# Splitting first- and second-choice row dispatch, spreading the second-choice scatters and the padding stores into the expert-tile phase, and pacing the first slot loads

A Trainium2 kernel in raw Bass, reviewed for correctness before it was run.

## The reference

~~~python
import numpy as np
import jax
import jax.numpy as jnp
def _softmax(x, axis=-1):
    return jax.nn.softmax(x, axis=axis)
def _gelu(x):
    return jax.nn.gelu(x, approximate=True)
def _silu(x):
    return jax.nn.silu(x)
def _sigmoid(x):
    return jax.nn.sigmoid(x)
def _layernorm(x, axis=-1, eps=1e-05):
    m = jnp.mean(x, axis=axis, keepdims=True)
    v = jnp.var(x, axis=axis, keepdims=True)
    return (x - m) / jnp.sqrt(v + eps)
def _scatter_add(tgt, idx, src, axis=0):
    return tgt.at[idx].add(src)
def _segment_sum(src, seg, n):
    return jax.ops.segment_sum(src, seg, n)
kernel_name = 'mk_adj_ffn_d1_adj_r2_e6e06a'
def setup_inputs(seed: int=0):
    np.random.seed(seed)
    _w = jnp.asarray
    def _rec_inputs():
        import jax
        import jax.numpy as jnp
        _gk = jax.random.key(seed)
        x = -0.0002928 + 1 * jax.random.normal(jax.random.fold_in(_gk, 1), (128, 64, 128), jnp.float32)
        _a = jax.random.bernoulli(jax.random.fold_in(_gk, 2), 0.125, (128, 64, 64))
        _a = jnp.logical_or(_a, jnp.swapaxes(_a, -1, -2))
        _a = jnp.logical_or(_a, jnp.eye(64, dtype=bool))
        _af = _a.astype(jnp.float32)
        _af = _af * jax.random.uniform(jax.random.fold_in(_gk, 3), (128, 64, 64), jnp.float32, 0.05, 1)
        adj = _af
        return (x, adj)
    x, adj = _rec_inputs()
    def _L0_gnn_setup():
        import jax, jax.numpy as jnp
        import numpy as np
        B, N, D, H = (8, 1024, 128, 512)
        RMS_EPS = 1e-06
        def _rmsnorm(h, w, eps=RMS_EPS):
            var = jnp.mean(jnp.square(h), axis=-1, keepdims=True)
            return h * jax.lax.rsqrt(var + eps) * w
        key = jax.random.key(seed)
        ks = jax.random.split(key, 5)
        x = jax.random.normal(ks[0], (B, N, D), dtype=jnp.float32)
        adjacency = jax.random.uniform(ks[1], (B, N, N), dtype=jnp.float32)
        epsilon = jnp.zeros((), dtype=jnp.float32)
        W1 = jax.random.normal(ks[2], (D, H), dtype=jnp.float32) * (1.0 / np.sqrt(D))
        b1 = jnp.zeros((H,), dtype=jnp.float32)
        rms_weight = jnp.ones((H,), dtype=jnp.float32)
        W2 = jax.random.normal(ks[3], (H, D), dtype=jnp.float32) * (1.0 / np.sqrt(H))
        b2 = jnp.zeros((D,), dtype=jnp.float32)
        return {'x': x, 'adjacency': adjacency, 'epsilon': epsilon, 'W1': W1, 'b1': b1, 'rms_weight': rms_weight, 'W2': W2, 'b2': b2}
    _L0_gnn_all = _L0_gnn_setup()
    _L0_gnn_in = {k: v for k, v in _L0_gnn_all.items() if k in ('epsilon', 'W1', 'b1', 'rms_weight', 'W2', 'b2')}
    del _L0_gnn_all
    def _L0_ffn_setup():
        import jax, jax.numpy as jnp
        import numpy as np
        TOP_K = 2
        key = jax.random.key(seed)
        ks = jax.random.split(key, 4)
        B, L, D, H, E = (8, 2048, 128, 512, 8)
        s = 0.02
        return {'x': jax.random.normal(ks[0], (B, L, D), jnp.float32), 'Wg': jax.random.normal(ks[1], (D, E), jnp.float32) * s, 'bg': jnp.zeros((E,), jnp.float32), 'W1': jax.random.normal(ks[2], (E, D, H), jnp.float32) * s, 'b1': jnp.zeros((E, H), jnp.float32), 'W2': jax.random.normal(ks[3], (E, H, D), jnp.float32) * s, 'b2': jnp.zeros((E, D), jnp.float32)}
    _L0_ffn_all = _L0_ffn_setup()
    _L0_ffn_in = {k: v for k, v in _L0_ffn_all.items() if k in ('Wg', 'bg', 'W1', 'b1', 'W2', 'b2')}
    del _L0_ffn_all
    return {'x': x, 'adj': adj, 'L0_gnn_epsilon': _L0_gnn_in['epsilon'], 'L0_gnn_W1': _L0_gnn_in['W1'], 'L0_gnn_b1': _L0_gnn_in['b1'], 'L0_gnn_rms_weight': _L0_gnn_in['rms_weight'], 'L0_gnn_W2': _L0_gnn_in['W2'], 'L0_gnn_b2': _L0_gnn_in['b2'], 'L0_ffn_Wg': _L0_ffn_in['Wg'], 'L0_ffn_bg': _L0_ffn_in['bg'], 'L0_ffn_W1': _L0_ffn_in['W1'], 'L0_ffn_b1': _L0_ffn_in['b1'], 'L0_ffn_W2': _L0_ffn_in['W2'], 'L0_ffn_b2': _L0_ffn_in['b2']}
def reference(x, adj, L0_gnn_epsilon, L0_gnn_W1, L0_gnn_b1, L0_gnn_rms_weight, L0_gnn_W2, L0_gnn_b2, L0_ffn_Wg, L0_ffn_bg, L0_ffn_W1, L0_ffn_b1, L0_ffn_W2, L0_ffn_b2):
    import jax
    import jax.numpy as jnp
    def _L0_gnn_ref(x, adjacency, epsilon, W1, b1, rms_weight, W2, b2):
        import jax, jax.numpy as jnp
        import numpy as np
        B, N, D, H = (8, 1024, 128, 512)
        RMS_EPS = 1e-06
        def _rmsnorm(h, w, eps=RMS_EPS):
            var = jnp.mean(jnp.square(h), axis=-1, keepdims=True)
            return h * jax.lax.rsqrt(var + eps) * w
        neighbor_sum = jnp.einsum('bnm,bmd->bnd', adjacency, x)
        agg = epsilon * x + neighbor_sum
        h = jnp.einsum('bnd,dh->bnh', agg, W1) + b1
        h = jax.nn.silu(_rmsnorm(h, rms_weight))
        out = jnp.einsum('bnh,hd->bnd', h, W2) + b2
        return out
    def _L0_ffn_ref(x, Wg, bg, W1, b1, W2, b2):
        import jax, jax.numpy as jnp
        import numpy as np
        TOP_K = 2
        B, L, D = x.shape
        E = W1.shape[0]
        xf = x.reshape(-1, D)
        gate_logits = xf @ Wg + bg
        top_w, top_i = jax.lax.top_k(gate_logits, TOP_K)
        top_w = jax.nn.softmax(top_w, axis=-1)
        w_dense = jnp.sum(jax.nn.one_hot(top_i, E, dtype=xf.dtype) * top_w[..., None], axis=1)
        out = jnp.zeros_like(xf)
        for e in range(E):
            h = jax.nn.gelu(xf @ W1[e] + b1[e], approximate=False)
            out = out + w_dense[:, e:e + 1] * (h @ W2[e] + b2[e])
        return out.reshape(B, L, D)
    x = x + _L0_gnn_ref(_layernorm(x, axis=-1), adj, L0_gnn_epsilon, L0_gnn_W1, L0_gnn_b1, L0_gnn_rms_weight, L0_gnn_W2, L0_gnn_b2)
    x = x + _L0_ffn_ref(_layernorm(x, axis=-1), L0_ffn_Wg, L0_ffn_bg, L0_ffn_W1, L0_ffn_b1, L0_ffn_W2, L0_ffn_b2)
    return x
_drawn_inputs = setup_inputs
def setup_inputs(seed=0):
    import zlib
    import numpy as np
    out = dict(_drawn_inputs(seed))
    spreads = {'L0_gnn_b1': (0.0, 0.295),
     'L0_gnn_rms_weight': (1.0, 0.2),
     'L0_gnn_b2': (0.0, 0.1),
     'L0_ffn_bg': (0.0, 0.1),
     'L0_ffn_b1': (0.0, 0.566),
     'L0_ffn_b2': (0.0, 0.1)}
    factors = {}
    for name, (base, spread) in spreads.items():
        noise = np.random.default_rng([zlib.crc32(name.encode()), seed]).standard_normal(out[name].shape)
        drawn = base * np.exp(spread * noise) if base else spread * noise
        out[name] = jnp.asarray(drawn.astype(out[name].dtype))
    for name, factor in factors.items():
        out[name] = (out[name] * factor).astype(out[name].dtype)
    return out
~~~

## The kernel before

This version passed the check below.

Parts that the change does not touch are left out, as marked.

~~~python
from contextlib import ExitStack
import numpy as np
import concourse.bass as bass
from concourse import mybir
F32 = mybir.dt.float32
BF16 = mybir.dt.bfloat16
I32 = mybir.dt.int32
U32 = mybir.dt.uint32
ALU = mybir.AluOpType
ACT = mybir.ActivationFunctionType
AX = mybir.AxisListType
P = 128
JT = 4
GROUP = JT * P
SLOTS = 128
TOP_K = 2
RING = 16
BLOCKS = 4
LN_EPS = 1e-5
RMS_EPS = 1e-6
EARLY_GROUPS = 12
STATS_AT = {-4: (0,), -3: (1, 2), -2: (3, 4), -1: (5, 6), 0: (7, 8, 9), 1: (10, 11, 12), 2: (13, 14), 3: (15,)}
TOKEN, WEIGHT, MEAN, RSTD, X2 = 0, 1, 3, 4, 5
WID = X2 + P
class Chain:
    def __init__(self, engine, sem):
        self.engine, self.sem, self.n = engine, sem, 0
    def link(self, instruction):
        self.n += 1
        instruction.then_inc(self.sem, 1)
        self.engine.wait_ge(self.sem, self.n)
def moe_gnn(nc, x, x_t, adj_t, epsilon, g_w1, g_b1, vectors, g_w2, g_b2, f_wg, f_bg, f_w1, f_w2, f_b2, out):
    T, D = out.shape
    H = g_w1.shape[1]
    E = f_wg.shape[1]
    NODES = 64
    C = H // P
    G = T // GROUP
    KE = TOP_K * E
    ZW = P + E
    PAY = X2 + ZW
    REGION = T + SLOTS
    DUMMY = E * REGION
    TILES = (T + E * (SLOTS - 1)) // SLOTS
    NT = TOP_K * TILES
    EARLY = (EARLY_GROUPS * GROUP - E * (SLOTS - 1)) // SLOTS
    BLOCK = 2 * C * P + C + P
    OB1, OB2, OW2 = C * P, C * P + C, C * P + C + P
    NV = vectors.shape[0]
    GRW, GB2, FB1 = 0, C, C + 1
    XT_RING, ADJ_RING = 4, 8
    AHEAD = 4
    assert D == P and C == 4 and G > 8 and SLOTS == P
    with ExitStack() as ctx:
        def sb(name, shape, dt=F32):
            return ctx.enter_context(nc.sbuf_tensor(name, shape, dt))
        def sem(name):
            return ctx.enter_context(nc.semaphore(name))
        rows = [nc.dram_tensor(f"dispatched_rows{k}", (DUMMY + SLOTS, WID), F32).ap() for k in range(TOP_K)]
        ident = sb("ident", [P, P])
        eps_ident = sb("eps_ident", [P, P])
        ones = sb("ones", [P, P])
        ones_bf = sb("ones_bf", [P, P], BF16)
        before = sb("before", [P, P], BF16)
        neg_half = sb("neg_half", [P, JT])
        expert_no = sb("expert_no", [P, E])
        tile_no = sb("tile_no", [P, 1])
        region_base = sb("region_base", [P, KE])
        pad_rows = sb("pad_rows", [P, WID])
        eps_col = sb("eps_col", [P, 1])
        bg_all = sb("bg_all", [P, E])
        w1b = sb("w1b", [P, H])
        quad = sb("quad", [P, P])
        w2e = sb("w2e", [P, C, ZW])
        wg = sb("wg", [P, E])
        ident_wg = sb("ident_wg", [P, ZW])
        b2_rows = sb("b2_rows", [P, P])
        b2_all = sb("b2_all", [P, ZW])
        vec_rows = sb("vec_rows", [NV, P])
        vec_cols = sb("vec_cols", [P, NV])
        experts = sb("experts", [P, E * BLOCK])
        block_w = sb("block_w", [P, BLOCKS, OW2])
        spare = block_w[:].rearrange("p b w -> p (b w)")
# ... lines 84 to 101 left out
        hidden = sb("hidden", [P, C, GROUP])
        payload = sb("payload", [P, G * JT, PAY])
        scaled = sb("scaled", [P, JT, E])
        logits = sb("logits", [P, JT, E])
        top_vals = sb("top_vals", [P, JT, 8])
        top_idx = sb("top_idx", [P, JT, 8], U32)
        top_no = sb("top_no", [P, JT, TOP_K])
        gap = sb("gap", [P, G * JT])
        half_tanh = sb("half_tanh", [P, G * JT])
        chosen = sb("chosen", [P, 2, JT * KE], BF16)
        next_row = sb("next_row", [P, KE])
        row_cand = sb("row_cand", [P, JT, KE])
        row_f = sb("row_f", [P, JT * TOP_K])
        row_idx = sb("row_idx", [P, G, JT * TOP_K], I32)
        region_end = sb("region_end", [P, KE], I32)
        count_i = sb("count_i", [P, KE], I32)
        tiles_i = sb("tiles_i", [P, KE], I32)
        tiles_f = sb("tiles_f", [P, KE])
        zeros_e = sb("zeros_e", [P, E])
        tiles_cum = sb("tiles_cum", [P, KE])
        taken_cum = sb("taken_cum", [P, E])
        taken = sb("taken", [P, E])
        taken_step = sb("taken_step", [P, E])
        first_row = sb("first_row", [P, TOP_K])
        skip = sb("skip", [P, KE])
        passed = sb("passed", [P, KE])
        skipped = sb("skipped", [P, KE])
        tile_expert = sb("tile_expert", [P, TOP_K])
        tile_row = sb("tile_row", [P, TOP_K])
        over = sb("over", [P, TOP_K])
        early_expert = sb("early_expert", [P, 1], I32)
        early_row = sb("early_row", [P, 1], I32)
        expert_tab = sb("expert_tab", [P, TOP_K], I32)
        row_tab = sb("row_tab", [P, TOP_K], I32)
        slot_rows = sb("slot_rows", [P, RING, WID])
        slot_n = sb("slot_n", [P, AHEAD + 1, P])
        slot_t = sb("slot_t", [P, 2, SLOTS])
        gelu_t = sb("gelu_t", [P, 2, C, SLOTS])
        y_bias = sb("y_bias", [P, 2, P])
        y_out = sb("y_out", [P, RING, P])
        ps = ctx.enter_context(nc.psum_tensor("ps", [P, 8, 512], F32))
        H_BANKS, X2_BANK, AGG_BANK, QR_BANK, SM_BANK = 3, 3, 5, 6, 7
        MS, PR, TO = 0, 64, 192
        LAST_GATE, LAST_RANKS = 2, 4
        TURN_BANK, Y_BANK, FH_BANKS = 5, X2_BANK, 3
# ... lines 147 to 160 left out
        var1_ready = sem("var1_ready")
        rstd1_ready = sem("rstd1_ready")
        xn_ready = sem("xn_ready")
        adj_ready = sem("adj_ready")
        agg_done = sem("agg_done")
        agg_copied = sem("agg_copied")
        q_done = sem("q_done")
        prod_ready = sem("prod_ready")
        ms_done = sem("ms_done")
        ms_ready = sem("ms_ready")
        rrms_ready = sem("rrms_ready")
        spread_done = sem("spread_done")
        agg_r_ready = sem("agg_r_ready")
        h_done = sem("h_done")
        hidden_ready = sem("hidden_ready")
        l2_done = sem("l2_done")
        x2_ready = sem("x2_ready")
        ln2_chain = sem("ln2_chain")
        var2_ready = sem("var2_ready")
        rstd2_ready = sem("rstd2_ready")
        gate_chain = sem("gate_chain")
        gap_ready = sem("gap_ready")
        tanh_ready = sem("tanh_ready")
        chosen_ready = sem("chosen_ready")
        prefix_done = sem("prefix_done")
        prefix_used = sem("prefix_used")
        row_chain = sem("row_chain")
        rows_ready = sem("rows_ready")
        early_dispatched = sem("early_dispatched")
        late_dispatched = sem("late_dispatched")
        table_chain = sem("table_chain")
        ends_ready = sem("ends_ready")
        padded = sem("padded")
        early_table_ready = sem("early_table_ready")
        tables_ready = sem("tables_ready")
        slots_loaded = [sem(f"slots_loaded{r}") for r in range(RING)]
        slots_normed = sem("slots_normed")
        slots_turned = sem("slots_turned")
        slots_copied = sem("slots_copied")
        block_ready = sem("block_ready")
        fh_done = sem("fh_done")
        gelu_ready = sem("gelu_ready")
        y_done = sem("y_done")
        y_chain = sem("y_chain")
        y_ready = sem("y_ready")
        added = [sem(f"added{r}") for r in range(RING)]
        def live(g):
            return 0 <= g < G
        def after(engine, semaphore, value):
            if value >= 1:
                engine.wait_ge(semaphore, value)
        def cols(g):
            return slice(g * JT, (g + 1) * JT)
        def expert_of(engine, i):
            if i < EARLY:
                place = early_expert[i:i + 1, 0:1]
            elif i < TILES:
                place = expert_tab[i - EARLY:i - EARLY + 1, 0:1]
            else:
                place = expert_tab[i - TILES:i - TILES + 1, 1:2]
            return engine.value_load(place, min_val=0, max_val=(E - 1) * BLOCK)
        def row_of(engine, i):
            if i < EARLY:
                place = early_row[i:i + 1, 0:1]
            elif i < TILES:
                place = row_tab[i - EARLY:i - EARLY + 1, 0:1]
            else:
                place = row_tab[i - TILES:i - TILES + 1, 1:2]
            return engine.value_load(place, min_val=0, max_val=DUMMY)
        block = ctx.enter_context(nc.Block())
        @block.sync
        def _(sp):
            def load_x(g):
                sp.dma_start(xs[:, cols(g), :], x[:, cols(g), :]).then_inc(x_loaded[g], 16)
            def load_adj(g):
                sp.dma_start(adj_in[:, g % ADJ_RING, :, :], adj_t[:, cols(g), :]).then_inc(adj_loaded[g], 16)
            def load_xt(g):
                sp.dma_start(xs_t[:, g % XT_RING, :],
                             x_t[:, g * GROUP:(g + 1) * GROUP]).then_inc(xt_loaded[g], 16)
            load_x(0)
            load_adj(0)
            for g in range(1, G):
                load_x(g)
                if g < ADJ_RING:
                    load_adj(g)
                if g <= XT_RING:
                    load_xt(g - 1)
            for e in range(E):
                blk = experts[:, e * BLOCK:(e + 1) * BLOCK]
                sp.dma_start(blk[:, 0:H], f_w1[e]).then_inc(experts_loaded, 16)
                sp.dma_start(blk[:, OW2:BLOCK].rearrange("p (c d) -> p c d", c=C),
                             f_w2[e].rearrange("(c p) d -> p c d", p=P)).then_inc(experts_loaded, 16)
                sp.dma_start(blk[:, OB2:OB2 + P],
                             f_b2[e:e + 1, :].to_broadcast([P, P])).then_inc(experts_loaded, 16)
            for g in range(XT_RING, G):
                if g + XT_RING < G:
                    sp.wait_ge(adj_ready, g + XT_RING - ADJ_RING + 1)
                    load_adj(g + XT_RING)
                sp.wait_ge(l2_done, g - XT_RING + 1)
                load_xt(g)
            sp.wait_ge(pool_consts, 5)
            for k in range(TOP_K):
                sp.dma_start(rows[k][DUMMY:DUMMY + SLOTS, :], pad_rows[:]).then_inc(padded, 16)
            def pad(k):
                for e in range(E):
                    g = k * E + e
                    end = sp.value_load(region_end[0:1, g:g + 1], min_val=0, max_val=DUMMY - SLOTS)
                    sp.dma_start(rows[k][bass.ds(end, SLOTS), :], pad_rows[:]).then_inc(padded, 16)
            def load_slots(i):
                r = i % RING
                if i >= RING:
                    sp.wait_ge(added[r], 16 * (i // RING))
                first = row_of(sp, i)
                sp.dma_start(slot_rows[:, r, :],
                             rows[i // TILES][bass.ds(first, SLOTS), :]).then_inc(slots_loaded[r], 16)
            sp.wait_ge(early_table_ready, 1)
            sp.wait_ge(early_dispatched, 16 * JT * TOP_K * EARLY_GROUPS)
            for i in range(RING):
                load_slots(i)
            sp.wait_ge(ends_ready, 1)
            pad(0)
            for i in range(RING, EARLY):
                load_slots(i)
            pad(1)
            sp.wait_ge(tables_ready, 1)
            sp.wait_ge(padded, 16 * (KE + TOP_K))
            sp.wait_ge(late_dispatched, 16 * JT * TOP_K * (G - EARLY_GROUPS))
            for i in range(EARLY, NT):
                load_slots(i)
            for r in range(RING):
                sp.wait_ge(added[r], 16 * len(range(r, NT, RING)))
        @block.gpsimd
        def _(pool):
            pool.memset(ident[:], 0.0).then_inc(pool_consts, 1)
            pool.memset(ones[:], 1.0)
            pool.memset(neg_half[:], -0.5)
            pool.wait_ge(pool_consts, 1)
            pool.affine_select(out=ident[:], in_=ident[:], compare_op=ALU.not_equal, fill=1.0,
                               base=0, pattern=[[-1, P]], channel_multiplier=1).then_inc(pool_consts, 1)
            pool.memset(before[:], 0.0).then_inc(pool_consts, 1)
            pool.memset(ones_bf[:], 1.0)
            pool.memset(pad_rows[:], 0.0)
            pool.iota(expert_no[:], [[1, E]], base=0, channel_multiplier=0,
                      allow_small_or_imprecise_dtypes=True)
            pool.wait_ge(pool_consts, 3)
            pool.affine_select(out=before[:], in_=before[:], compare_op=ALU.is_ge, fill=1.0,
                               base=0, pattern=[[-1, P]], channel_multiplier=1).then_inc(pool_consts, 1)
            def pow_ln1(g):
                pool.wait_ge(var1_ready, g + 1)
                pool.tensor_tensor(rstd1[:, cols(g)], var1[:, cols(g)], neg_half[:],
                                   ALU.pow).then_inc(rstd1_ready, 1)
            def pow_ln2(g):
                pool.wait_ge(var2_ready, g + 1)
                pool.tensor_tensor(payload[:, cols(g), RSTD], var2[:, cols(g)], neg_half[:],
                                   ALU.pow).then_inc(rstd2_ready, 1)
            def pow_rms(g):
                pool.wait_ge(ms_ready, g + 1)
                pool.tensor_tensor(rrms[:, cols(g)], mean_sq[:, cols(g)], neg_half[:],
                                   ALU.pow).then_inc(rrms_ready, 1)
            def dispatch(g, tiles):
                pool.wait_ge(rows_ready, g + 1)
                for j in tiles:
                    for k in range(TOP_K):
                        pool.indirect_dma_start(
                            rows[k], bass.IndirectOffsetOnAxis(row_idx[:, g, j * TOP_K + k:j * TOP_K + k + 1], 0),
                            payload[:, g * JT + j, 0:WID], None).then_inc(
                                early_dispatched if g < EARLY_GROUPS else late_dispatched, 16)
            for s in range(-4, G + 2):
                if s == -2:
                    pool.iota(tile_no[:], [[1, 1]], base=0, channel_multiplier=1,
                              allow_small_or_imprecise_dtypes=True)
                    pool.memset(pad_rows[:, TOKEN:TOKEN + 1].bitcast(I32), T)
                    pool.iota(payload[:, :, TOKEN].bitcast(I32), [[P, G * JT]], base=0,
                              channel_multiplier=1).then_inc(pool_consts, 1)
                if live(s - 1):
                    pow_ln2(s - 1)
                if live(s - 2):
                    dispatch(s - 2, (0, 1))
                for g in STATS_AT.get(s, ()):
                    pow_ln1(g)
                if live(s + 2):
                    pow_rms(s + 2)
                if live(s - 2):
                    dispatch(s - 2, (2, 3))
            for i in range(NT):
                r = i % RING
                if i == TILES:
                    for q in range(RING):
                        pool.wait_ge(added[q], 16 * len(range(q, TILES, RING)))
                pool.wait_ge(y_ready, i + 1)
                token = bass.IndirectOffsetOnAxis(slot_rows[:, r, TOKEN:TOKEN + 1].bitcast(I32), 0)
                if i < TILES:
                    pool.indirect_dma_start(out, token, y_out[:, r, :], None, bounds_check=T - 1,
                                            oob_is_err=False).then_inc(added[r], 16)
                else:
                    pool.indirect_dma_start(out, token, y_out[:, r, :], None, bounds_check=T - 1,
                                            oob_is_err=False, compute_op=ALU.add).then_inc(added[r], 16)
        @block.tensor
        def _(pe):
            def bank(b, first, width):
                return ps[:, b, first:first + width]
            def setup_quad():
                pe.wait_ge(setup_dve, 2)
                for c in range(C):
                    mm = pe.transpose(bank(1, c * P, P), w1b[:, c * P:(c + 1) * P], ident[:])
                mm.then_inc(setup_pe, 1)
                pe.wait_ge(setup_act, 1)
                for c in range(C):
                    mm = pe.matmul(bank(2, 0, P), w1b_t[:, c, :], w1b_t[:, c, :],
                                   start=(c == 0), stop=(c == C - 1))
                mm.then_inc(setup_pe, 1)
                pe.wait_ge(setup_act, 2)
            def setup_turns():
                pe.wait_ge(gate_loaded, 32)
                pe.matmul(bank(4, 0, E), ones[:], wg[:], start=True, stop=True).then_inc(setup_pe, 1)
                pe.transpose(bank(3, 0, NV), vec_rows[:], ident[0:NV, 0:NV]).then_inc(setup_pe, 1)
                pe.wait_ge(w2_loaded, 48)
                for c in range(C):
                    mm = pe.transpose(bank(0, c * P, P), w2e[:, c, 0:P], ident[:])
                mm.then_inc(setup_pe, 1)
            def setup_gate():
                pe.wait_ge(setup_act, 3)
                pe.wait_ge(setup_dve, 6)
                for c in range(C):
                    pe.matmul(bank(1, c * E, E), w2_t[:, c, :], ident_wg[:, P:ZW], start=True, stop=True)
                pe.matmul(bank(1, C * E, E), b2_rows[:], ident_wg[:, P:ZW],
                          start=True, stop=True).then_inc(setup_pe, 1)
# ... lines 388 to 413 left out
            def first_layer(s, chunks):
                pe.wait_ge(agg_r_ready, s + 1)
                for c in chunks:
                    n = C * s + c
                    after(pe, hidden_ready, n - H_BANKS + 1)
                    pe.matmul(bank(n % H_BANKS, 0, GROUP), w1b[:, c * P:(c + 1) * P], agg_r[:, s % 2, :],
                              start=True, stop=True).then_inc(h_done, 1)
            def x2_part(j):
                return bank(X2_BANK + j % 2, j // 2 * ZW, ZW)
            def residual(s, j):
                pe.matmul(x2_part(j), xs_t[:, s % XT_RING, j * P:(j + 1) * P], ident_wg[:],
                          start=True, stop=False)
            def second_layer(s, j):
                for c in range(C):
                    if j == 0:
                        pe.wait_ge(hidden_ready, C * s + c + 1)
                    mm = pe.matmul(x2_part(j), hidden[:, c, j * P:(j + 1) * P], w2e[:, c, :],
                                   start=False, stop=(c == C - 1))
                return mm
            def prefix(g):
# ... lines 434 to 436 left out
                W = JT * KE
                pe.matmul(bank(SM_BANK, PR, W), before[:], ch, start=True, stop=False)
                for d in range(1, JT):
                    pe.matmul(ps[:, SM_BANK, PR + d * KE:PR + W], ones_bf[:], ch[:, 0:W - d * KE],
                              start=False, stop=(d == JT - 1))
                for j in range(JT):
                    mm = pe.matmul(bank(SM_BANK, TO, KE), ones_bf[:], ch[:, j * KE:(j + 1) * KE],
                                   start=(j == 0), stop=(j == JT - 1))
                mm.then_inc(prefix_done, 1)
            pe.wait_ge(pool_consts, 4)
            pe.wait_ge(w1_loaded, 32)
            pe.matmul(bank(0, 0, H), ones[:], w1g, start=True, stop=True).then_inc(setup_pe, 1)
            for s in range(-3, G):
                if s == -2:
                    setup_quad()
                if live(s):
                    if s == 0:
                        pe.wait_ge(setup_dve, 9)
                    first_layer(s, (0, 1))
                if live(s + 1):
                    spread(s + 1)
                if live(s):
                    first_layer(s, (2, 3))
                if live(s + 2):
                    quadratic(s + 2)
                if s == -2:
                    setup_turns()
                if live(s):
                    pe.wait_ge(xt_loaded[s], 16)
                    after(pe, x2_ready, 2 * s)
                    residual(s, 0)
                    residual(s, 1)
                    second_layer(s, 0)
                    second_layer(s, 1)
                if live(s + 2):
                    sum_squares(s + 2)
                if s == -1:
                    setup_gate()
                if live(s):
                    residual(s, 2)
                    second_layer(s, 2)
                if live(s - 1):
                    prefix(s - 1)
                if live(s):
                    residual(s, 3)
                    second_layer(s, 3).then_inc(l2_done, 1)
                if live(s + 3):
                    aggregate(s + 3)
            def turn(i):
                pe.wait_ge(slots_normed, i + 1)
                after(pe, slots_copied, i - 1)
                pe.transpose(bank(TURN_BANK + i % 2, 0, P), slot_n[:, i % (AHEAD + 1), :], ident[:]).then_inc(slots_turned, 1)
            def layer1(i):
                pe.wait_ge(slots_copied, i + 1)
                pe.wait_ge(block_ready, i + 1)
                for c in range(C):
                    after(pe, gelu_ready, 2 * (2 * i + c // 2 - FH_BANKS + 1))
                    mm = pe.matmul(bank((2 * i + c // 2) % FH_BANKS, c % 2 * SLOTS, SLOTS),
                                   block_w[:, i % BLOCKS, c * P:(c + 1) * P], slot_t[:, i % 2, :],
                                   start=True, stop=True)
                    if c % 2:
                        mm.then_inc(fh_done, 1)
            def layer2(i):
                if i == EARLY:
                    pe.wait_ge(tables_ready, 1)
                at = expert_of(pe, i)
                pe.wait_ge(gelu_ready, C * i + C)
                after(pe, y_chain, i - 1)
                if i == 0:
                    pe.wait_ge(x2_ready, 2 * G)
                for c in range(C):
                    mm = pe.matmul(bank(Y_BANK + i % 2, 0, P), gelu_t[:, i % 2, c, :],
                                   experts[:, bass.ds(at + (OW2 + c * P), P)],
                                   start=(c == 0), stop=(c == C - 1))
                mm.then_inc(y_done, 1)
            pe.wait_ge(early_table_ready, 1)
            turn(0)
            turn(1)
            layer1(0)
            for i in range(1, NT):
                if i == LAST_RANKS:
                    prefix(G - 1)
                if i + 1 < NT:
                    turn(i + 1)
                layer1(i)
                layer2(i - 1)
            layer2(NT - 1)
        @block.scalar
        def _(act):
# ... lines 526 to 541 left out
            def silu(s, c):
                act.wait_ge(h_done, C * s + c + 1)
                if c == 0:
                    after(act, l2_done, s)
                act.activation(hidden[:, c, :], ps[:, (C * s + c) % H_BANKS, :], ACT.Silu,
                               scale=vec_cols[:, GRW + c:GRW + c + 1]).then_inc(hidden_ready, 1)
# ... lines 548 to 556 left out
            for s in range(-3, G):
                if s == -2:
                    turn_w1()
                if live(s):
                    if s == 0:
                        act.wait_ge(setup_dve, 5)
                    for c in range(C):
                        silu(s, c)
                if s == -2:
                    turn_w2()
                if live(s - 1):
                    tanh(s - 1)
                if live(s + 3):
                    copy_agg(s + 3)
            def copy_slots(i):
                act.wait_ge(slots_turned, i + 1)
                after(act, fh_done, 2 * (i - 1))
                act.copy(slot_t[:, i % 2, :], ps[:, TURN_BANK + i % 2, 0:SLOTS]).then_inc(slots_copied, 1)
            def gelu(i):
                after(act, y_done, i - 1)
                for c in range(C):
                    act.wait_ge(fh_done, 2 * i + c // 2 + 1)
                    act.activation(gelu_t[:, i % 2, c, :],
                                   ps[:, (2 * i + c // 2) % FH_BANKS, c % 2 * SLOTS:(c % 2 + 1) * SLOTS], ACT.Gelu,
                                   bias=block_w[:, i % BLOCKS, OB1 + c:OB1 + c + 1]).then_inc(gelu_ready, 1)
            copy_slots(0)
            for i in range(NT):
                if i == LAST_GATE:
                    tanh(G - 1)
                if i + 1 < NT:
                    copy_slots(i + 1)
                gelu(i)
        @block.vector
        def _(dve):
# ... lines 591 to 595 left out
            def stats1_of(g):
# ... lines 597 to 602 left out
                ln1.link(m)
                dve.tensor_scalar(var1[:, cols(g)], mv1[:, cols(g), 1], LN_EPS, None,
                                  ALU.add).then_inc(var1_ready, 1)
            def norm1(g):
                dve.wait_ge(rstd1_ready, g + 1)
# ... lines 608 to 613 left out
            def place_adj(g):
                dve.wait_ge(adj_loaded[g], 16)
                after(dve, agg_done, g - 3)
                for h in range(P // NODES):
                    half = slice(h * NODES, (h + 1) * NODES)
                    m = dve.tensor_tensor(
                        adj_blocks[half, g % 4, :, half], adj_in[half, g % ADJ_RING, :, :],
                        eps_ident[half, half].rearrange("p (a n) -> p a n", a=1).to_broadcast([NODES, JT, NODES]),
                        ALU.add)
                m.then_inc(adj_ready, 1)
            def product(g):
# ... lines 625 to 627 left out
            def mean_square(g):
                dve.wait_ge(ms_done, g + 1)
                dve.tensor_scalar(mean_sq[:, cols(g)], ps[:, SM_BANK, MS:MS + JT], RMS_EPS, RMS_EPS,
                                  ALU.add, ALU.max).then_inc(ms_ready, 1)
            def scale_agg(g):
                dve.wait_ge(spread_done, g + 1)
                after(dve, h_done, C * (g - 1))
                dve.tensor_tensor(agg_r[:, g % 2, :], agg[:, g % 3, :], ps[:, QR_BANK, :],
                                  ALU.mult).then_inc(agg_r_ready, 1)
            def second_norm(g):
                dve.wait_ge(l2_done, g + 1)
                mine = payload[:, cols(g), :]
                for h in range(2):
                    m = dve.tensor_tensor(
                        payload[:, g * JT + h:(g + 1) * JT:2, X2:PAY],
                        ps[:, X2_BANK + h, 0:2 * ZW].rearrange("p (j w) -> p j w", j=2),
                        b2_all[:].rearrange("p (a w) -> p a w", a=1).to_broadcast([P, 2, ZW]), ALU.add)
                    m.then_inc(x2_ready, 1)
                dve.wait_ge(x2_ready, 2 * (g + 1))
                for j in range(JT):
                    m = dve.bn_stats(stats2[:, j, :], payload[:, g * JT + j, X2:X2 + P])
                ln2.link(m)
                for j in range(JT):
                    m = dve.bn_aggr(payload[:, g * JT + j, MEAN:RSTD + 1], stats2[:, j, :])
                ln2.link(m)
                dve.tensor_scalar(var2[:, cols(g)], mine[:, :, RSTD], LN_EPS, None,
                                  ALU.add).then_inc(var2_ready, 1)
            def gate_scores(g):
                dve.wait_ge(rstd2_ready, g + 1)
                mine = payload[:, cols(g), :]
                gate.link(dve.tensor_tensor(scaled[:], mine[:, :, X2 + P:PAY],
                                            mine[:, :, RSTD:RSTD + 1].to_broadcast([P, JT, E]), ALU.mult))
                gate.link(dve.tensor_tensor(logits[:], scaled[:],
                                            bg_all[:].rearrange("p (a e) -> p a e", a=1).to_broadcast([P, JT, E]),
                                            ALU.add))
                for j in range(JT):
                    m = dve.max(top_vals[:, j, :], logits[:, j, :])
                gate.link(m)
            def gate_choice(g):
# ... lines 667 to 670 left out
                gate.link(m)
                gate.link(dve.tensor_copy(top_no[:], top_idx[:, :, 0:TOP_K]))
                after(dve, prefix_done, g - 1)
                for k in range(TOP_K):
                    m = dve.tensor_tensor(
                        chosen[:, g % 2, :].rearrange("p (j k e) -> p j k e", j=JT, k=TOP_K)[:, :, k, :],
                        top_no[:, :, k:k + 1].to_broadcast([P, JT, E]),
                        expert_no[:].rearrange("p (a e) -> p a e", a=1).to_broadcast([P, JT, E]),
                        ALU.is_equal)
                m.then_inc(chosen_ready, 1)
            def place_rows(g):
                dve.wait_ge(prefix_done, g + 1)
                ranks.link(dve.tensor_tensor(
                    row_cand[:], ps[:, SM_BANK, PR:PR + JT * KE].rearrange("p (j g) -> p j g", j=JT),
                    next_row[:].rearrange("p (a g) -> p a g", a=1).to_broadcast([P, JT, KE]), ALU.add))
                dve.tensor_tensor(next_row[:], next_row[:], ps[:, SM_BANK, TO:TO + KE],
                                  ALU.add).then_inc(prefix_used, 1)
                ranks.link(dve.tensor_tensor(
                    row_cand[:], row_cand[:], chosen[:, g % 2, :].rearrange("p (j g) -> p j g", j=JT), ALU.mult))
                ranks.link(dve.tensor_reduce(
                    row_f[:], row_cand[:].rearrange("p j (k e) -> p (j k) e", k=TOP_K), AX.X, ALU.add))
                dve.wait_ge(tanh_ready, g + 1)
                for k in range(TOP_K):
                    dve.tensor_scalar(payload[:, cols(g), WEIGHT + k], half_tanh[:, cols(g)], 0.5 - k, 0.5,
                                      ALU.mult, ALU.add)
                dve.tensor_copy(row_idx[:, g, :], row_f[:]).then_inc(rows_ready, 1)
            def setup_w1():
                dve.wait_ge(eps_loaded, 16)
                dve.wait_ge(pool_consts, 4)
                eps.link(dve.tensor_scalar(eps_ident[:], ident[:], eps_col[:, 0:1], None, ALU.mult))
                place_adj(0)
                dve.wait_ge(w1_loaded, 32)
# ... lines 703 to 773 left out
            def last_tables_2():
# ... lines 775 to 783 left out
                tables.link(dve.tensor_scalar(expert_tab[:], tile_expert[:], float(E - 1), float(BLOCK),
                                              ALU.min, ALU.mult))
                dve.tensor_scalar(row_tab[:], tile_row[:], float(DUMMY), None, ALU.min).then_inc(tables_ready, 1)
            eps = Chain(dve, eps_chain)
            eps.link(dve.memset(adj_blocks[:], 0.0))
# ... lines 789 to 817 left out
            def copy_block(i, at):
                after(dve, y_done, i - BLOCKS + 1)
                dve.tensor_copy(block_w[:, i % BLOCKS, :], experts[:, bass.ds(at, OW2)]).then_inc(block_ready, 1)
            def norm_slots(i):
                dve.wait_ge(slots_loaded[i % RING], 16 * (i // RING + 1))
                after(dve, slots_turned, i - AHEAD)
                row = slot_rows[:, i % RING, :]
                dve.tensor_scalar(slot_n[:, i % (AHEAD + 1), :], row[:, X2:WID], row[:, MEAN:MEAN + 1], row[:, RSTD:RSTD + 1],
                                  ALU.subtract, ALU.mult).then_inc(slots_normed, 1)
            def finish(i):
                r, k = i % RING, i // TILES
                dve.wait_ge(y_done, i + 1)
                dve.tensor_tensor(y_bias[:, i % 2, :], ps[:, Y_BANK + i % 2, 0:P],
                                  block_w[:, i % BLOCKS, OB2:OB2 + P], ALU.add).then_inc(y_chain, 1)
                dve.wait_ge(y_chain, i + 1)
                after(dve, added[r], 16 * (i // RING))
# ... lines 834 to 838 left out
                else:
                    m = dve.tensor_scalar(y_out[:, r, :], y_bias[:, i % 2, :], weight, None, ALU.mult)
                m.then_inc(y_ready, 1)
            copy_block(0, expert_of(dve, 0))
            copy_block(1, expert_of(dve, 1))
# ... lines 844 to 867 left out
_IN = ["x", "x_t", "adj_t", "epsilon", "g_w1", "g_b1", "vectors", "g_w2", "g_b2", "f_wg", "f_bg", "f_w1", "f_w2",
       "f_b2"]
def kernel(x, adj, L0_gnn_epsilon, L0_gnn_W1, L0_gnn_b1, L0_gnn_rms_weight, L0_gnn_W2, L0_gnn_b2,
# ... lines 871 to 873 left out
    B, N, D = x.shape
    E = L0_ffn_Wg.shape[1]
# ... lines 876 to 894 left out
    for name in _IN:
        a = np.ascontiguousarray(given[name])
        arrays[f"in_{name}"] = a
        args.append(nc.dram_tensor(f"in_{name}", a.shape, mybir.dt.from_np(a.dtype), kind="ExternalInput").ap())
    out = nc.dram_tensor("out_y", (B * N, D), F32, kind="ExternalOutput").ap()
# ... lines 900 to 903 left out
~~~

## The change

The change takes the second-choice scatters off the path to the first expert tiles. Each token's first-choice row is dispatched as soon as its group is ranked, while second-choice rows trickle out on their own semaphore, two per group and then one per two finished first-choice tiles. The padding stores are interleaved with slot loads, and the first sixteen slot loads are paced by TensorE and VectorE progress so that they do not crowd the earlier traffic. On TensorE, `prefix(s - 1)` moves behind the last second-layer matmul so that `l2_done` comes sooner.

~~~diff
--- before.py
+++ after.py
@@ -49,9 +49,9 @@
     NV = vectors.shape[0]
     GRW, GB2, FB1 = 0, C, C + 1
     XT_RING, ADJ_RING = 4, 8
     AHEAD = 4
-    assert D == P and C == 4 and G > 8 and SLOTS == P
+    assert EARLY >= RING + KE and D == P and C == 4 and G > 8 and SLOTS == P
     with ExitStack() as ctx:
         def sb(name, shape, dt=F32):
             return ctx.enter_context(nc.sbuf_tensor(name, shape, dt))
         def sem(name):
@@ -187,8 +187,9 @@
         row_chain = sem("row_chain")
         rows_ready = sem("rows_ready")
         early_dispatched = sem("early_dispatched")
         late_dispatched = sem("late_dispatched")
+        second_dispatched = sem("second_dispatched")
         table_chain = sem("table_chain")
         ends_ready = sem("ends_ready")
         padded = sem("padded")
         early_table_ready = sem("early_table_ready")
@@ -260,33 +261,41 @@
                 load_xt(g)
             sp.wait_ge(pool_consts, 5)
             for k in range(TOP_K):
                 sp.dma_start(rows[k][DUMMY:DUMMY + SLOTS, :], pad_rows[:]).then_inc(padded, 16)
-            def pad(k):
-                for e in range(E):
-                    g = k * E + e
-                    end = sp.value_load(region_end[0:1, g:g + 1], min_val=0, max_val=DUMMY - SLOTS)
-                    sp.dma_start(rows[k][bass.ds(end, SLOTS), :], pad_rows[:]).then_inc(padded, 16)
+            def pad(g):
+                end = sp.value_load(region_end[0:1, g:g + 1], min_val=0, max_val=DUMMY - SLOTS)
+                sp.dma_start(rows[g // E][bass.ds(end, SLOTS), :], pad_rows[:]).then_inc(padded, 16)
             def load_slots(i):
                 r = i % RING
                 if i >= RING:
                     sp.wait_ge(added[r], 16 * (i // RING))
                 first = row_of(sp, i)
                 sp.dma_start(slot_rows[:, r, :],
                              rows[i // TILES][bass.ds(first, SLOTS), :]).then_inc(slots_loaded[r], 16)
             sp.wait_ge(early_table_ready, 1)
-            sp.wait_ge(early_dispatched, 16 * JT * TOP_K * EARLY_GROUPS)
+            sp.wait_ge(early_dispatched, 16 * JT * EARLY_GROUPS)
             for i in range(RING):
+                if i < 4:
+                    sp.wait_ge((h_done, h_done, prefix_done, l2_done)[i],
+                               (C * (G - 2) + 1, C * (G - 1), G - 2, G - 1)[i])
+                elif i < 6:
+                    sp.wait_ge(h_done, (C * (G - 1) + 1, C * G)[i - 4])
+                else:
+                    sp.wait_ge(slots_normed, i - 5)
                 load_slots(i)
             sp.wait_ge(ends_ready, 1)
-            pad(0)
             for i in range(RING, EARLY):
                 load_slots(i)
-            pad(1)
+                if i - RING < KE:
+                    pad(i - RING)
             sp.wait_ge(tables_ready, 1)
             sp.wait_ge(padded, 16 * (KE + TOP_K))
-            sp.wait_ge(late_dispatched, 16 * JT * TOP_K * (G - EARLY_GROUPS))
-            for i in range(EARLY, NT):
+            sp.wait_ge(late_dispatched, 16 * JT * (G - EARLY_GROUPS))
+            for i in range(EARLY, TILES):
+                load_slots(i)
+            sp.wait_ge(second_dispatched, 16 * JT * G)
+            for i in range(TILES, NT):
                 load_slots(i)
             for r in range(RING):
                 sp.wait_ge(added[r], 16 * len(range(r, NT, RING)))
         @block.gpsimd
@@ -316,16 +325,30 @@
             def pow_rms(g):
                 pool.wait_ge(ms_ready, g + 1)
                 pool.tensor_tensor(rrms[:, cols(g)], mean_sq[:, cols(g)], neg_half[:],
                                    ALU.pow).then_inc(rrms_ready, 1)
-            def dispatch(g, tiles):
+            def dispatch(g, j, k):
+                if k == 1:
+                    signal = second_dispatched
+                else:
+                    signal = early_dispatched if g < EARLY_GROUPS else late_dispatched
                 pool.wait_ge(rows_ready, g + 1)
-                for j in tiles:
-                    for k in range(TOP_K):
-                        pool.indirect_dma_start(
-                            rows[k], bass.IndirectOffsetOnAxis(row_idx[:, g, j * TOP_K + k:j * TOP_K + k + 1], 0),
-                            payload[:, g * JT + j, 0:WID], None).then_inc(
-                                early_dispatched if g < EARLY_GROUPS else late_dispatched, 16)
+                pool.indirect_dma_start(
+                    rows[k], bass.IndirectOffsetOnAxis(row_idx[:, g, j * TOP_K + k:j * TOP_K + k + 1], 0),
+                    payload[:, g * JT + j, 0:WID], None).then_inc(signal, 16)
+            def dispatch_second(n):
+                if n < G * JT:
+                    dispatch(n // JT, n % JT, 1)
+            def write_tile(i):
+                r = i % RING
+                pool.wait_ge(y_ready, i + 1)
+                token = bass.IndirectOffsetOnAxis(slot_rows[:, r, TOKEN:TOKEN + 1].bitcast(I32), 0)
+                if i < TILES:
+                    pool.indirect_dma_start(out, token, y_out[:, r, :], None, bounds_check=T - 1,
+                                            oob_is_err=False).then_inc(added[r], 16)
+                else:
+                    pool.indirect_dma_start(out, token, y_out[:, r, :], None, bounds_check=T - 1,
+                                            oob_is_err=False, compute_op=ALU.add).then_inc(added[r], 16)
             for s in range(-4, G + 2):
                 if s == -2:
                     pool.iota(tile_no[:], [[1, 1]], base=0, channel_multiplier=1,
                               allow_small_or_imprecise_dtypes=True)
@@ -334,28 +357,28 @@
                               channel_multiplier=1).then_inc(pool_consts, 1)
                 if live(s - 1):
                     pow_ln2(s - 1)
                 if live(s - 2):
-                    dispatch(s - 2, (0, 1))
+                    dispatch(s - 2, 0, 0)
+                    dispatch(s - 2, 1, 0)
+                if live(s - 3):
+                    dispatch_second(2 * (s - 3))
                 for g in STATS_AT.get(s, ()):
                     pow_ln1(g)
                 if live(s + 2):
                     pow_rms(s + 2)
                 if live(s - 2):
-                    dispatch(s - 2, (2, 3))
+                    dispatch(s - 2, 2, 0)
+                    dispatch(s - 2, 3, 0)
+                if live(s - 3):
+                    dispatch_second(2 * (s - 3) + 1)
             for i in range(NT):
-                r = i % RING
                 if i == TILES:
                     for q in range(RING):
                         pool.wait_ge(added[q], 16 * len(range(q, TILES, RING)))
-                pool.wait_ge(y_ready, i + 1)
-                token = bass.IndirectOffsetOnAxis(slot_rows[:, r, TOKEN:TOKEN + 1].bitcast(I32), 0)
-                if i < TILES:
-                    pool.indirect_dma_start(out, token, y_out[:, r, :], None, bounds_check=T - 1,
-                                            oob_is_err=False).then_inc(added[r], 16)
-                else:
-                    pool.indirect_dma_start(out, token, y_out[:, r, :], None, bounds_check=T - 1,
-                                            oob_is_err=False, compute_op=ALU.add).then_inc(added[r], 16)
+                write_tile(i)
+                if i < TILES and i % 2:
+                    dispatch_second(2 * (G - 1) + i // 2)
         @block.tensor
         def _(pe):
             def bank(b, first, width):
                 return ps[:, b, first:first + width]
@@ -474,13 +497,12 @@
                     setup_gate()
                 if live(s):
                     residual(s, 2)
                     second_layer(s, 2)
+                    residual(s, 3)
+                    second_layer(s, 3).then_inc(l2_done, 1)
                 if live(s - 1):
                     prefix(s - 1)
-                if live(s):
-                    residual(s, 3)
-                    second_layer(s, 3).then_inc(l2_done, 1)
                 if live(s + 3):
                     aggregate(s + 3)
             def turn(i):
                 pe.wait_ge(slots_normed, i + 1)
~~~

## The check

The check is the build for the chip, then a run in the instruction-level simulator with its race detector on. The run must end, and the outputs must be finite and agree with the reference within bounds. The ways it can end:

A. it passes
B. a data race: two accesses to the same memory (SBUF, PSUM or DRAM) that nothing orders, a PSUM bank conflict among them
C. a semaphore race: a wait that different increments can meet, or an increment or clear that is not ordered with a wait and can change what the wait sees
D. deadlock or hang: instructions wait on each other for ever, whether the build finds the cycle, the simulator stops, or the run times out
E. NaN or inf turns up in an output or on the way
F. wrong values: finite, but they differ from the reference by more than the check allows
G. a read of memory that was never written or still holds another tile's data, or an access out of bounds
H. the build refuses the kernel: no space, an operand or instruction that the hardware rules do not allow, or a check of the builder such as low-precision accumulation
I. the chip stops the program with an error

## The review, before the run

Numbers: T = 8192, G = 16, JT = 4, E = 8, KE = 16, TILES = 71, NT = 142, EARLY = 40, RING = 16, AHEAD = 4. The new assert reads 40 >= 32 and holds.

**Dispatch counts.**
- `early_dispatched` gets 12·4 increments of 16, which is 768 and matches `16 * JT * EARLY_GROUPS`.
- `late_dispatched` gets 4·4·16 = 256, which matches.
- `second_dispatched` needs 16·4·16 = 1024. The `s` loop issues n = 0..29, since `live(s - 3)` covers 0..14. The tile loop issues n = 30 + i//2 at odd i, so n = 63 goes out at i = 67 and i = 69 is skipped by the guard. All 64 are issued once.
- Each wait asks for the full total, so the DMA page's warning about partial counts does not apply.

**Padding.** There are 16 region pads plus 2 dummy pads, which matches `16 * (KE + TOP_K)`. Each pad starts at the final `region_end`, and early tiles lie wholly below it. The early loads, the late and second-choice scatters, and the pads therefore touch different DRAM rows. Loads of `rows[1]` wait for `padded` and `second_dispatched`.

**First sixteen loads.** The waits on `h_done` 57, 60, 61 and 64, `prefix_done` 14 and `l2_done` 15 are met by TensorE's main loop, which needs no slot load. Load i >= 6 needs norm i-6, which needs load i-6, so there is no cycle.

**TensorE reorder.** `residual(s, 3)` and `second_layer(s, 3)` add no new wait ahead of `prefix`. `chosen` reuse still waits on `prefix_done`. The order of `sum_squares` and `prefix` on bank 7 is unchanged. Readers of `l2_done` need only the second-layer work, which is still complete at that point.

**Buffers held longer.** `payload` and `row_idx` hold every group and are not rings, so late second-choice scatters still read good data. `write_tile` is the old body, and the accumulate phase still waits for all first-choice writes.

**Least trusted place: the tail of the second-choice scatters against VectorE's lookahead.** The following chain runs through the new code.
- `load_slots(71)` waits for `sp.wait_ge(second_dispatched, 16 * JT * G)`.
- The 64th scatter (n = 63) sits behind `write_tile(67)` in the pool queue, because of `dispatch_second(2 * (G - 1) + i // 2)`.
- `write_tile(67)` waits for `y_ready` 68, which is `finish(67)` on VectorE.
- `norm_slots(71)` waits for `slots_loaded[7]` at 80, which is load 71.

VectorE runs its stream in order, so everything depends on whether `norm_slots(71)` precedes `finish(67)`. The VectorE tile loop is not shown.

The name AHEAD, the ring of AHEAD + 1 in `slot_n`, and the wait `after(dve, slots_turned, i - AHEAD)` point to `norm_slots(i + AHEAD)` in trip i. That puts norm 71 in trip 67. TensorE needs norm i+2 before `layer2(i)`, so normalising ahead of `finish` is the natural order. TensorE's loop runs `layer2(i - 1)` in trip i, and a VectorE loop written the same way would run `finish(i - 1)`, which puts `finish(67)` later still.

In either form VectorE blocks on load 71, SP blocks on the last scatter, and the pool blocks on `finish(67)`. The cycle closes with at least n = 63 unsent. TensorE and ScalarE give no way out, since both can complete tile 67 with only norm 69.

The schedule is safe only if `finish(i)` is placed before `norm_slots(i + 4)` in the same trip. Before the change every scatter was issued ahead of the first tile write, so this dependency did not exist. The new assert does not cover it: 67 + 4 = 71 = TILES leaves no margin.

Numerics, operand shapes and SBUF space are essentially untouched, and one more semaphore is small against the 256 on the core, of which some are reserved.

Chances: A 34, B 3, C 2, D 57, E 0, F 2, G 1, H 1, I 0.

Forecast: D

## The result

The version deadlocked.

~~~text
DeadlockException: Deadlock detected!
simulate(): machine quiescent with 9 timeline(s) still parked — deadlock:
  core 0 I-13277: parked on SemWait { wait: SyncWait { sync_type: semaphore, id: 215, ant_name: Some("fh_done"), wait_mode: sem_ge_imm, wait_value: Some(139), wait_reg: None }, receive_overhead_ns: 8 }
  core 0 I-13279: parked on DeviceAcquire { device: Engine { engine: Activation, component: WAIT_STAGE }, role: OTHER, parts: DeviceParts { mask: 65535, mode: 0 } }
  core 0 I-13281: parked on DeviceAcquire { device: Engine { engine: Activation, component: WAIT_STAGE }, role: OTHER, parts: DeviceParts { mask: 65535, mode: 0 } }
  core 0 I-13283: parked on DeviceAcquire { device: Engine { engine: Activation, component: WAIT_STAGE }, role: OTHER, parts: DeviceParts { mask: 65535, mode: 0 } }
  core 0 I-13285: parked on DeviceAcquire { device: Engine { engine: Activation, component: WAIT_STAGE }, role: OTHER, parts: DeviceParts { mask: 65535, mode: 0 } }
  core 0 I-1443: parked on SemWait { wait: SyncWait { sync_type: semaphore, id: 189, ant_name: Some("second_dispatched"), wait_mode: sem_ge_imm, wait_value: Some(1024), wait_reg: None }, receive_overhead_ns: 0 }
  core 0 I-17052: parked on SemWait { wait: SyncWait { sync_type: semaphore, id: 202, ant_name: Some("slots_loaded7"), wait_mode: sem_ge_imm, wait_value: Some(80), wait_reg: None }, receive_overhead_ns: 11 }
  core 0 I-3418: parked on SemWait { wait: SyncWait { sync_type: semaphore, id: 219, ant_name: Some("y_ready"), wait_mode: sem_ge_imm, wait_value: Some(68), wait_reg: None }, receive_overhead_ns: 8 }
  core 0 I-8380: parked on SemWait { wait: SyncWait { sync_type: semaphore, id: 214, ant_name: Some("block_ready"), wait_mode: sem_ge_imm, wait_value: Some(70), wait_reg: None }, receive_overhead_ns: 12 }
  Core 0: SP waits for PL, PL waits for DVE, DVE waits for SP.
  Core 0: SP is stuck at I-1443 (EventSemaphore, just before kernel.py:230): second_dispatched (Sem189) is 1008 and must be >= 1024. PL I-3423 (DMACopy, kernel.py:335) would add 16, but comes 3 instructions after I-3418, where PL is stuck.
  Core 0: PL is stuck at I-3418 (RegisterMove, just before kernel.py:346): y_ready (Sem219) is 67 and must be >= 68. DVE I-17073 (TensorScalarPtr, kernel.py:859) would add 1, but comes 9 instructions after I-17052, where DVE is stuck; 74 more instructions would add to it.
[cut]
~~~

## The repair

A later version passed the same check. Against the failing version:

~~~diff
--- before.py
+++ after.py
@@ -370,20 +370,22 @@
                     dispatch(s - 2, 2, 0)
                     dispatch(s - 2, 3, 0)
                 if live(s - 3):
                     dispatch_second(2 * (s - 3) + 1)
             for i in range(NT):
                 if i == TILES:
                     for q in range(RING):
                         pool.wait_ge(added[q], 16 * len(range(q, TILES, RING)))
                 write_tile(i)
-                if i < TILES and i % 2:
-                    dispatch_second(2 * (G - 1) + i // 2)
+                done = 2 * (G - 1)
+                left, until = G * JT - done, TILES - 11
+                if i < until and (i + 1) * left // until > i * left // until:
+                    dispatch_second(done + i * left // until)
         @block.tensor
         def _(pe):
             def bank(b, first, width):
                 return ps[:, b, first:first + width]
             def setup_quad():
                 pe.wait_ge(setup_dve, 2)
                 for c in range(C):
                     mm = pe.transpose(bank(1, c * P, P), w1b[:, c * P:(c + 1) * P], ident[:])
                 mm.then_inc(setup_pe, 1)
~~~

## Why

**Fault.** The last second-choice scatter was queued behind a tile write that cannot happen until that scatter has landed. Two lines set this up: `dispatch_second(2 * (G - 1) + i // 2)` under `if i < TILES and i % 2:`, and `sp.wait_ge(second_dispatched, 16 * JT * G)` ahead of load 71.

With G = 16, JT = 4 and TILES = 71, the main `s` loop sends scatters n = 0..29. The tile loop sends n = 30 + i // 2 at odd i. The last one, n = 63, therefore comes in trip 67, after `write_tile(67)`.

Code order on each of the three engines:
- **SP:** the wait for `second_dispatched` >= 1024 stands before `load_slots(71)`, the first load of the loop from TILES.
- **Pool:** `write_tile(67)`, which waits for `y_ready` >= 68, stands before scatter 63.
- **VectorE:** `norm_slots(71)` stands before `finish(67)`. The norm waits for `slots_loaded[7]` >= 16·(71 // 16 + 1) = 80. The tool puts the next `y_ready` increment "9 instructions after I-17052".

SP waits for Pool's scatter, Pool for VectorE's finish, and VectorE for SP's load. None can pass its own wait.

The values agree with this count:
- `second_dispatched` is 1008, which is 63·16, so exactly one scatter is missing.
- `y_ready` is 67, so `finish(0)` to `finish(66)` ran. The next add is `finish(67)`, and the 74 after it are tiles 68 to 141.
- The other parked waits follow from VectorE's stop. `block_ready` >= 70 is TensorE in `layer1(69)`, and `fh_done` >= 139 = 2·69 + 1 is ScalarE in `gelu(69)`. Both are past what tile 67 needs.

Before the change, the pool issued every scatter ahead of the tile loop. No load then depended on a tile write except through the ring's `added` waits.

**Repair.** The new code has `done` = 30, `left` = 34 and `until` = 60. A scatter goes out in trip i when (i + 1)·34 // 60 exceeds i·34 // 60. This happens 34 times below trip 60, for n = 30..63, each once.

The last is in trip 59: 59·34 // 60 = 33 and 60·34 // 60 = 34, so n = 63 follows `write_tile(59)`. That write needs `finish(59)`. The failing run already had `finish(66)` behind it when it stopped at `norm_slots(71)`, so the edge from Pool back to the blocked part of VectorE is gone.

SP also does not need trip 59 in order to reach its wait. Load 70 needs `added[6]` >= 64, which is writes 6, 22, 38 and 54.

This cures the fault. The wait for all 1024 still protects the loads of `rows[1]`, and the passing run kept it. `until = TILES - 11` does the work, and the floor-division spacing lets 34 scatters fit into 60 trips. By the `y_ready` count, a last scatter no later than trip 66 would also break the cycle (not run).

The shown diff alters only these lines. The padding interleave, the pacing of the first sixteen loads, the move of `prefix(s - 1)` and the new assert therefore remain in the version that passed and did not cause the deadlock.

**Not settled.** VectorE's tile loop is among the lines left out, so the trip in which `norm_slots(71)` stands is not shown. The tool fixes only that it follows `finish(66)` and precedes `finish(67)`.

## On a chip

It would hang on a chip as well, though no chip run is shown. The cycle is made of the kernel's own semaphore waits in three in-order instruction streams, and the Trainium skill's page "Debugging Trainium Hangs" lists an unsatisfiable set of semaphore waits as a cause of a kernel-level hang.

## The review in hindsight

The forecast was right and named the exact cycle before the run. The deciding step was to tie the last scatter to a tile, "The 64th scatter (n = 63) sits behind `write_tile(67)` in the pool queue", and then set tile 67 against load 71 through VectorE's lookahead. The tool reports that same chain with the predicted values: 1024, 68 and 80.

The VectorE loop was left out, so the order of `norm_slots(71)` and `finish(67)` had to be inferred. The review drew it from `AHEAD`, the `slot_n` ring of AHEAD + 1 and the wait `after(dve, slots_turned, i - AHEAD)`. It also stated a placement, `finish(i)` before `norm_slots(i + 4)`, that would have broken this cycle. The run confirmed the inference: `finish(67)` comes after the blocked norm.

It also checked that TensorE and ScalarE could finish tile 67 without norm 71. The parked waits in `layer1(69)` and `gelu(69)` bear this out. No real flaw shows. Matching totals on `second_dispatched` were noted as safe for the count alone and were not taken as proof that the increments could all be issued.

## What to carry to other kernels

When work that a later load needs is moved into a loop that waits on results, find the trip that issues the last piece and what that trip waits for. Compare it with how far ahead of its own finishing step the consumer reads. Check that the last issue follows a trip whose result is produced before the consumer blocks on the first dependent load. A total of increments that equals the wait does not show that the wait can be met: the last increment may stand behind that wait in a cycle of queues.
